# A change to a kernel

A Trainium2 kernel in Tile for eight cores. Each change is traced through the code before it is run; then its result is given, and at the end why.

## The reference

~~~python
import numpy as np
import jax
import jax.numpy as jnp
def _softmax(x, axis=-1):
    return jax.nn.softmax(x, axis=axis)
def _gelu(x):
    return jax.nn.gelu(x, approximate=True)
def _silu(x):
    return jax.nn.silu(x)
def _sigmoid(x):
    return jax.nn.sigmoid(x)
def _layernorm(x, axis=-1, eps=1e-05):
    m = jnp.mean(x, axis=axis, keepdims=True)
    v = jnp.var(x, axis=axis, keepdims=True)
    return (x - m) / jnp.sqrt(v + eps)
def _scatter_add(tgt, idx, src, axis=0):
    return tgt.at[idx].add(src)
def _segment_sum(src, seg, n):
    return jax.ops.segment_sum(src, seg, n)
kernel_name = 'mk_rec_standalone_d1_rec_r8_a6d737'
def setup_float32(seed: int=0):
    np.random.seed(seed)
    _w = jnp.asarray
    def _rec_inputs():
        import jax
        import jax.numpy as jnp
        _rk = jax.random.key(0)
        r_x = -0.000112629 + 1.00026 * jax.random.normal(jax.random.fold_in(_rk, 1), (1024, 50, 300), jnp.float32)
        r_label_embedding = -1.64977e-06 + 0.999867 * jax.random.normal(jax.random.fold_in(_rk, 2), (1024, 200, 300), jnp.float32)
        return (r_x, r_label_embedding)
    r_x, r_label_embedding = _rec_inputs()
    def _L0_rec_setup():
        import jax, jax.numpy as jnp
        import numpy as np
        E, U, C, T, N, B, K = (300, 300, 4, 8, 50, 512, 200)
        P = E * (E - 1) // 2
        PAD = jnp.float32(-2 ** 32 + 1)
        def _attn_pool(x, mask, w_a, b_a, w_b):
            score = jnp.exp((x @ w_a + b_a) @ w_b)
            score = jnp.where(mask == 0, PAD, score)
            p = jax.nn.softmax(score, axis=1)
            return jnp.einsum('bne,bn->be', x, p[..., 0])
        key = jax.random.key(0)
        ks = jax.random.split(key, 20)
        s = 0.02
        return {'x': jax.random.normal(ks[0], (B, N, E), jnp.float32), 'label_embedding': jax.random.normal(ks[1], (B, K, U), jnp.float32), 'w1': jax.random.normal(ks[2], (E, T), jnp.float32) * s, 'b1': jnp.zeros((T,), jnp.float32), 'w2': jax.random.normal(ks[3], (T, 1), jnp.float32) * s, 'w3': jax.random.normal(ks[4], (E, T), jnp.float32) * s, 'b3': jnp.zeros((T,), jnp.float32), 'w4': jax.random.normal(ks[5], (T, 1), jnp.float32) * s, 'w5': jax.random.normal(ks[6], (2 * E, E), jnp.float32) * s, 'b5': jnp.zeros((E,), jnp.float32), 'w6': jax.random.normal(ks[7], (E, E), jnp.float32) * s, 'b6': jnp.zeros((E,), jnp.float32), 'w7': jax.random.normal(ks[8], (P, E), jnp.float32) * s, 'b7': jnp.zeros((E,), jnp.float32), 'w8': jax.random.normal(ks[9], (2 * E, U), jnp.float32) * s, 'b8': jnp.zeros((U,), jnp.float32), 'v': jax.random.uniform(ks[10], (E, C), jnp.float32)}
    _L0_rec_all = _L0_rec_setup()
    _L0_rec_in = {k: v for k, v in _L0_rec_all.items() if k in ('w1', 'b1', 'w2', 'w3', 'b3', 'w4', 'w5', 'b5', 'w6', 'b6', 'w7', 'b7', 'w8', 'b8', 'v')}
    del _L0_rec_all
    return {'r_x': r_x, 'r_label_embedding': r_label_embedding, 'L0_rec_w1': _L0_rec_in['w1'], 'L0_rec_b1': _L0_rec_in['b1'], 'L0_rec_w2': _L0_rec_in['w2'], 'L0_rec_w3': _L0_rec_in['w3'], 'L0_rec_b3': _L0_rec_in['b3'], 'L0_rec_w4': _L0_rec_in['w4'], 'L0_rec_w5': _L0_rec_in['w5'], 'L0_rec_b5': _L0_rec_in['b5'], 'L0_rec_w6': _L0_rec_in['w6'], 'L0_rec_b6': _L0_rec_in['b6'], 'L0_rec_w7': _L0_rec_in['w7'], 'L0_rec_b7': _L0_rec_in['b7'], 'L0_rec_w8': _L0_rec_in['w8'], 'L0_rec_b8': _L0_rec_in['b8'], 'L0_rec_v': _L0_rec_in['v']}
def reference_float32(r_x, r_label_embedding, L0_rec_w1, L0_rec_b1, L0_rec_w2, L0_rec_w3, L0_rec_b3, L0_rec_w4, L0_rec_w5, L0_rec_b5, L0_rec_w6, L0_rec_b6, L0_rec_w7, L0_rec_b7, L0_rec_w8, L0_rec_b8, L0_rec_v):
    import jax
    import jax.numpy as jnp
    def _L0_rec_ref(x, label_embedding, w1, b1, w2, w3, b3, w4, w5, b5, w6, b6, w7, b7, w8, b8, v):
        import jax, jax.numpy as jnp
        import numpy as np
        E, U, C, T, N, B, K = (300, 300, 4, 8, 50, 512, 200)
        P = E * (E - 1) // 2
        PAD = jnp.float32(-2 ** 32 + 1)
        def _attn_pool(x, mask, w_a, b_a, w_b):
            score = jnp.exp((x @ w_a + b_a) @ w_b)
            score = jnp.where(mask == 0, PAD, score)
            p = jax.nn.softmax(score, axis=1)
            return jnp.einsum('bne,bn->be', x, p[..., 0])
        mask = jnp.sign(jnp.sum(jnp.abs(x), axis=2))[..., None]
        q1 = _attn_pool(x, mask, w1, b1, w2)
        q2 = _attn_pool(x, mask, w3, b3, w4)
        h = jnp.concatenate([q1, q2], axis=1) @ w5 + b5
        f6 = h @ w6 + b6
        iu, ju = jnp.triu_indices(E, k=1)
        g = (v @ v.T)[iu, ju]
        cross = h[:, iu] * h[:, ju] * g
        f7 = cross @ w7 + b7
        out8 = jnp.concatenate([f6, f7], axis=1) @ w8 + b8
        return jnp.einsum('bu,bku->bk', out8, label_embedding)
    y = _L0_rec_ref(r_x, r_label_embedding, L0_rec_w1, L0_rec_b1, L0_rec_w2, L0_rec_w3, L0_rec_b3, L0_rec_w4, L0_rec_w5, L0_rec_b5, L0_rec_w6, L0_rec_b6, L0_rec_w7, L0_rec_b7, L0_rec_w8, L0_rec_b8, L0_rec_v)
    return y
_drawn_inputs = setup_float32
def setup_float32(seed=0):
    import zlib
    import numpy as np
    out = dict(_drawn_inputs(seed))
    spreads = {'L0_rec_b1': (0.0, 0.8),
     'L0_rec_b3': (0.0, 0.8),
     'L0_rec_b5': (0.0, 0.1),
     'L0_rec_b6': (0.0, 0.1),
     'L0_rec_b7': (0.0, 0.1),
     'L0_rec_b8': (0.0, 0.1)}
    factors = {'L0_rec_w1': 8.0, 'L0_rec_w2': 8.0, 'L0_rec_w3': 8.0, 'L0_rec_w4': 8.0}
    for name, (base, spread) in spreads.items():
        noise = np.random.default_rng([zlib.crc32(name.encode()), seed]).standard_normal(out[name].shape)
        drawn = base * np.exp(spread * noise) if base else spread * noise
        out[name] = jnp.asarray(drawn.astype(out[name].dtype))
    for name, factor in factors.items():
        out[name] = (out[name] * factor).astype(out[name].dtype)
    return out
def setup_inputs():
    return {k: jnp.asarray(v).astype(jnp.bfloat16) for k, v in setup_float32(0).items()}
def reference(**inputs):
    out = reference_float32(**{k: v.astype(jnp.float32) for k, v in inputs.items()})
    return jax.tree.map(lambda v: v.astype(jnp.bfloat16), out)
~~~

## The kernel

This version passes the check below. Parts that the changes do not touch are left out, as marked.

~~~python
import numpy as np
import ml_dtypes
import concourse.bass as bass
from concourse import mybir
from concourse.masks import make_identity
dt = mybir.dt
BF = dt.bfloat16
F32 = dt.float32
OP = mybir.AluOpType
AF = mybir.ActivationFunctionType
AX = mybir.AxisListType
S8 = ("core_a", "core_b", "hbm")
GROUPS = [list(range(8))]
E = 300
T, R = 6, 8
PAD = -4294967295.0
SPLIT = [(3, 12), (3, 12)] + [(3, 12)] * 3 + [(4, 9), (5, 6), (6, 6)]
PIECES = ((0, 3), (3, 6), (6, 8))
QC = ((0, 1), (2, 3))
def input_shard_spec():
    return {"r_x": (S8, None, None), "r_label_embedding": (S8, None, None)}
def _tables():
    blocks = []
    for jb in range(38):
        lo, hi = 1 + R * jb, min(R * jb + R, 299)
        j0 = min(lo, 292)
        for ib in range(50):
            i0 = T * ib
            if i0 >= hi:
                continue
            blocks.append((i0, j0, lo, hi))
    assert len(blocks) <= 1024
    idx = np.zeros((8, 128, 4 + T), np.int32)
    msk = np.zeros((8, 128, T, R), np.float32)
    for n in range(1024):
        c, p = n % 8, n // 8
        i0, j0, lo, hi = blocks[n] if n < len(blocks) else (0, 1, 1, 0)
        idx[c, p, 0], idx[c, p, 1], idx[c, p, 8], idx[c, p, 9] = i0, j0, E + i0, E + j0
        for a in range(T):
            i = i0 + a
            idx[c, p, 2 + a] = i * (599 - i) // 2 + j0 - i - 1
            for t in range(R):
                j = j0 + t
                if lo <= j <= hi and i < j:
                    msk[c, p, a, t] = 1.0
    assert idx.min() >= 0 and idx[:, :, 2:8].max() + R <= 44850
    return idx, msk
def kernel(tc, ins, outs):
    nc = tc.nc
    x, lab, w7 = ins["r_x"], ins["r_label_embedding"], ins["L0_rec_w7"]
    W = {k: ins["L0_rec_" + k] for k in ("w1", "b1", "w2", "w3", "b3", "w4", "w5", "b5", "w6", "b6", "b7", "w8", "b8", "v")}
# ... lines 52 to 63 left out
        for h in range(2):
            bm_np[16 * (k + 1) * h:16 * (k + 1) * (h + 1), 2 + 2 * k + h] = 1.0
    bm_d = nc.inline_tensor(bm_np, name="half_msk")
    hdr = [nc.dram_tensor(f"h_all{q}", [len(QC[q]), E, 256], BF) for q in range(2)]
    with (
        tc.sbuf_pool(name="const", bufs=1) as cp,
        tc.sbuf_pool(name="work", bufs=2) as wk,
        tc.psum_pool(name="ps", bufs=1) as pp,
    ):
        mine = [cp.tile([16, hi - lo, 200], BF, name=f"mine{lo}") for lo, hi in PIECES]
        every = [nc.dram_tensor(f"res_all{lo}", [8, hi - lo, 16, 200], BF) for lo, hi in PIECES]
        frs = [cp.tile([128, E], BF, name=f"fr{s}") for s in range(8)]
        with (
            tc.collective(
                replica_groups=GROUPS,
                shared_outs=[h[:, :, :] for h in hdr] + [f[:] for f in frs] + [e[:, :, :, :] for e in every],
                sems=11 + len(PIECES),
            ) as cc,
        ):
            _body(tc, nc, cc, cp, wk, pp, x, lab, w7, W, idx_d, msk_d, cst_d, bm_d, hdr, mine, every, frs, outs)
def _body(tc, nc, cc, cp, wk, pp, x, lab, w7, W, idx_d, msk_d, cst_d, bm_d, hdr, mine, every, frs, outs):
    V, A, G, P, SP = nc.vector, nc.scalar, nc.gpsimd, nc.tensor, nc.sync
    big = lambda nm: wk.tile([128, 25, E], BF, name=nm, tag="big", bufs=4)
    def psum(shape, dtype, nm, tag="mm", bufs=3):
        return pp.tile(shape, dtype, name=nm, tag=tag, bufs=bufs)
    xq = []
    def load_x(q, parts):
        xt = big(f"xt{q}")[0:100, 0:16, :]
        for lo, hi in parts:
            d = SP.dma_start(out=xt[:, lo:hi, :], in_=x[32 * q + 2 * lo:32 * q + 2 * hi].rearrange("(g t) n e -> (t n) g e", t=2))
        xq.append(xt)
        return d
    w13 = cp.tile([100, 2, 3, 8], BF, name="w13")
    w24 = cp.tile([128, 2, 8], BF, name="w24")
    b13 = cp.tile([64, 2, 8], BF, name="b13")
    it = cp.tile([128, 4 + T], dt.int32, name="it")
    row = lambda k: W[k].rearrange("t o -> (t o)")[None, :].to_broadcast([128, 8]) if len(W[k].shape) == 2 else W[k][None, :].to_broadcast([128, 8])
    with nc.allow_non_contiguous_dma(reason="small weights"):
        for h, a in enumerate(("w1", "w3")):
            A.dma_start(out=w13[:, h], in_=W[a][:, :].rearrange("(c p) t -> p c t", p=100))
        A.dma_start(out=w24[:, 0], in_=row("w2"))
        load_x(0, ((0, 8), (8, 16)))
        SP.dma_start(out=w24[:, 1], in_=row("w4"))
        load_x(1, ((0, 16),))
        pid = G.partition_id()
        G.dma_start(out=it[:], in_=idx_d[bass.ds(pid, 1), :, :].rearrange("a p n -> (a p) n"))
        for h in range(2):
            for k, a in enumerate((("b1", "w2"), ("b3", "w4"))[h]):
                G.dma_start(out=b13[32 * h:32 * h + 32, k], in_=row(a)[0:32])
    bm = cp.tile([100, 6], F32, name="bm")
    SP.dma_start(out=bm[:], in_=bm_d[:, :])
    w5 = cp.tile([100, 6 * E + 28], BF, name="w5")
    SP.dma_start(out=w5[:, 0:6 * E].rearrange("p (c e) -> p c e", c=6), in_=W["w5"][:, :].rearrange("(c p) e -> p c e", p=100))
    load_x(2, ((0, 16),))
    br = cp.tile([9, 100], BF, name="br")
    for k, b in enumerate(("b5", "b6", "b7")):
        SP.dma_start(out=br[3 * k:3 * k + 3, :], in_=W[b][:].rearrange("(c e) -> c e", c=3))
    load_x(3, ((0, 16),))
    mk = cp.tile([128, T, R], F32, name="mk")
    pid2 = SP.partition_id()
    SP.dma_start(out=mk[:], in_=msk_d[bass.ds(pid2, 1), :, :, :].rearrange("a p n m -> (a p) n m"))
    cs = cp.tile([128, 256], BF, name="cs")
    SP.dma_start(out=cs[:], in_=cst_d[:, :])
    b8 = cp.tile([1, E], BF, name="b8")
    SP.dma_start(out=b8[:], in_=W["b8"][:].rearrange("(o e) -> o e", o=1))
    sel = cs[:, 0:128]
    gat = cs[:, 128:256].rearrange("p (g b) -> p g b", g=8)
    w6 = cp.tile([100, 3, E], BF, name="w6")
    w8 = cp.tile([100, 6, E], BF, name="w8")
    lts = []
    st = {}
    def load_label(s_, gate):
        lt = big(f"lt{s_}")
        for lo, hi in ((0, 13), (13, 25)):
            d = SP.dma_start(out=lt[:, lo:hi, :], in_=lab[16 * s_:16 * (s_ + 1), :, :].rearrange("b (g k) u -> (b g) k u", g=8)[:, lo:hi, :])
            if lo == 0:
                tc.add_manual_dep(d.ins, gate.ins.name, mybir.DependencyInfo(mybir.DependencyClass.Sync, mybir.DependencyReason.DATA), reason="keep the DMA queues short for the exchanges")
        lts.append(lt)
    with tc.manual_schedule():
        warm = cp.tile([128, 256], BF, name="warm")
        V.memset(warm[:], 0.0)
        ones = cp.tile([1, 128], BF, name="ones")
        V.memset(ones[:], 1.0)
        ident = cp.tile([128, 128], BF, name="ident")
        make_identity(nc, ident[:])
        idf = cp.tile([100, 100], F32, name="idf")
        make_identity(nc, idf[:])
        V.memset(w5[:, 6 * E:], 0.0)
        base = cp.tile([128, E], BF, name="base")
        V.memset(base[:], 0.0)
        bTb = cp.tile([100, 3], BF, name="bTb")
        xTs = [cp.tile([100, 828], BF, name=f"xT{k}") for k in range(6)]
        for xT in xTs:
            V.memset(xT[:, 800:], 0.0)
        tl = cp.tile([1, 8], F32, name="tl")
        A.activation(tl[:], ones[0:1, 0:8], AF.Exp)
        scb = psum([128, 64, 2, 2], F32, "scb", "res", 1)
        scs = scb[:]
        pw_ = psum([128, 256], F32, "pwarm", "acc", 2)
        def busy(n):
            for _ in range(n):
                P.matmul(pw_[:], lhsT=warm[:, 0:128], rhs=warm[:, 0:256], start=True, stop=True)
        busy(18)
        def mask_ops(q):
            Q = q // 2
            nf = len(QC[Q])
            xu = xq[q].bitcast(dt.uint16)
            if q == QC[Q][0]:
                st["am", Q] = wk.tile([100, 32], F32, name="am")
                st.setdefault(("zz", Q), None)
                if st["zz", Q] is None:
                    st["zz", Q] = wk.tile([100, 2, 64], F32, name="zz")
            am, zz = st["am", Q], st["zz", Q]
            mm = wk.tile([100, 16, 284], dt.uint16, name="mm", tag="prod")
            flat = mm[:].rearrange("p g n -> p (g n)")
            m1, m2, m3, m4 = [flat[:, 16 * o:16 * (o + n)].rearrange("p (g n) -> p g n", g=16) for o, n in ((0, 150), (150, 76), (226, 38), (264, 20))]
            m1h = [lambda e, g=g: e.tensor_tensor(out=m1[:, g], in0=xu[:, g, 0:150], in1=xu[:, g, 150:300], op=OP.bitwise_or) for g in (slice(0, 8), slice(8, 16))]
            if q != 2:
                m1h[1](G)
            if q == 3:
                m1h[0](G)
            yield
            if q < 3:
                m1h[0](V)
            if q == 2:
                yield
            if q == 2:
                m1h[1](V)
                yield
            V.tensor_tensor(out=m2, in0=m1[:, :, 0:76], in1=m1[:, :, 74:150], op=OP.bitwise_or)
            yield
            V.tensor_tensor(out=m3, in0=m2[:, :, 0:38], in1=m2[:, :, 38:76], op=OP.bitwise_or)
            yield
            V.tensor_tensor(out=m4, in0=m3[:, :, 0:20], in1=m3[:, :, 18:38], op=OP.bitwise_or)
            yield
            V.tensor_scalar(m4, m4, 0x7FFF, None, op0=OP.bitwise_and)
            yield
            o = 16 * (q - QC[Q][0])
            V.tensor_reduce(out=am[:, o:o + 16], in_=m4, axis=AX.X, op=OP.max)
            yield
            if q == QC[Q][-1]:
                n = 16 * nf
                V.tensor_scalar(zz[:, 1, 0:2 * n].rearrange("p (h g) -> p h g", h=2), am[:, None, 0:n].to_broadcast([100, 2, n]), 0.0, PAD, op0=OP.is_equal, op1=OP.mult)
            yield
        def step(gen, n=1):
            for _ in range(n):
                next(gen, None)
        pbds = [cp.tile([100, 4, 144 * len(QC[q])], BF, name=f"pbd{q}") for q in range(2)]
        ms = [mask_ops(q) for q in range(4)]
        for q in range(2):
            V.memset(pbds[q][:], 0.0)
        step(ms[0], 1)
        step(ms[1], 1)
        vi = cp.tile([128, T * 4], BF, name="vi")
        vj = cp.tile([128, R * 4], BF, name="vj")
        off = lambda k: bass.IndirectOffsetOnAxis(ap=it[:, k:k + 1], axis=0)
        G.indirect_dma_start(out=vi[:], out_offset=None, in_=W["v"][:, :], in_offset=off(0))
        G.indirect_dma_start(out=vj[:], out_offset=None, in_=W["v"][:, :], in_offset=off(1))
        wt = [cp.tile([128, R, E], BF, name=f"wt{a}") for a in range(T)]
        def load_w7(a):
            st["w7", a] = G.indirect_dma_start(out=wt[a][:].rearrange("p r e -> p (r e)"), out_offset=None, in_=w7[:, :], in_offset=off(2 + a))
        for a in range(4):
            load_w7(a)
        gp = cp.tile([128, T, R, 4], F32, name="gp")
        sela = cp.tile([128, 128, 8], BF, name="sela")
        gg = cp.tile([128, T, R], F32, name="gg")
        def pair_tables():
            vj4 = vj[:].rearrange("p (r c) -> p r c", c=4)
            for a in range(T):
                G.tensor_tensor(out=gp[:, a], in0=vj4, in1=vi[:, None, a * 4:(a + 1) * 4].to_broadcast([128, R, 4]), op=OP.mult)
        def make_sela():
            st["sela"] = G.tensor_copy(sela[:], ident[:, :, None].to_broadcast([128, 128, 8]))
        def pair_g():
            V.tensor_reduce(out=gg[:], in_=gp[:], axis=AX.X, op=OP.add)
            V.tensor_tensor(out=gg[:], in0=gg[:], in1=mk[:], op=OP.mult)
        todo = {0: [], 1: [], 2: []}
        for a_ in range(T):
            for t_ in range(R):
                todo[2 if (a_, t_) in ((4, 5), (5, 1), (5, 5)) else 1 if t_ in (3, 4, 6) or (a_, t_) == (4, 1) else 0].append((a_, t_))
        def scale(eng, n):
            for _ in range(min(n, len(todo[eng]))):
                a, t = todo[eng].pop(0)
                o, sc = wt[a][:, t, :], gg[:, a, t:t + 1]
                if eng == 2:
                    G.tensor_scalar(o, o, sc, None, op0=OP.mult)
                elif eng == 1:
                    A.activation(o, o, AF.Copy, scale=sc)
                else:
                    V.tensor_scalar(o, o, sc, None, op0=OP.mult)
        wab = cp.tile([100, 3, 2, 2], BF, name="wab")
        bz = cp.tile([64, 1], F32, name="bz")
        bT = cp.tile([100, 9], F32, name="bT")
        def score_weights():
            wp = cp.tile([100, 3, 2, 8], F32, name="wp")
            ws = cp.tile([100, 3, 2], F32, name="ws")
            V.tensor_tensor(out=wp[:], in0=w13[:].rearrange("p h c t -> p c h t"), in1=w24[0:100, None].to_broadcast([100, 3, 2, 8]), op=OP.mult)
            V.tensor_reduce(out=ws[:], in_=wp[:], axis=AX.X, op=OP.add)
            V.tensor_copy(wab[:, :, :, 0], ws[:])
            V.tensor_tensor(out=wab[:, :, :, 1], in0=ws[:], in1=wab[:, :, :, 0], op=OP.subtract)
        def score_bias():
            bp = cp.tile([64, 8], F32, name="bp")
            V.tensor_tensor_reduce(out=bp[:], in0=b13[:, 0], in1=b13[:, 1], scale=1.0, scalar=0.0, op0=OP.mult, op1=OP.add, accum_out=bz[:])
        def bias_T():
            pbt = psum([100, 9], BF, "pbt")
            P.transpose(pbt[:], br[:], ident[0:9, 0:9])
            V.tensor_copy(bT[:], pbt[:])
            V.tensor_copy(bTb[:], pbt[:, 6:9])
        def tr(u, cs_=range(3)):
            q, hf = u // 2, u % 2
            for c in cs_:
                pt = psum([100, 8, 100], BF, "pt", *(("acc", 2) if c == 1 else ("tp", 2)))
                if c == 2:
                    busy(2)
                for g in range(8):
                    P.transpose(pt[:, g, :], xq[q][:, 8 * hf + g, c * 100:(c + 1) * 100], ident[0:100, 0:100])
                xT = xTs[3 * hf + c][:, 0:800].rearrange("p (g m) -> p g m", g=8)
                if c == 1 and u not in (2, 3):
                    V.tensor_copy(xT, pt[:])
                else:
                    A.copy(xT, pt[:])
        def score(u):
            for g in range(8):
                for c in range(3):
                    P.matmul(scs[:, 8 * u + g], lhsT=xTs[3 * (u % 2) + c][:, g * 100:g * 100 + 128], rhs=wab[:, c].rearrange("p h l -> p (h l)"), start=(c == 0), stop=(c == 2), skip_group_check=True)
        def zsum(Q):
            n = 16 * len(QC[Q])
            if ("zz", Q) not in st:
                st["zz", Q] = wk.tile([100, 2, 64], F32, name="zz")
            V.tensor_reduce(out=st["zz", Q][:, 0, 0:2 * n].rearrange("p (h g) -> p g h", h=2), in_=scs[0:100, 16 * QC[Q][0]:16 * QC[Q][0] + n], axis=AX.X, op=OP.add)
        def z0(Q):
            nf = len(QC[Q])
            n = 32 * nf
            zz = st["zz", Q]
            zt = psum([64, 2, 100], F32, "zt")
            for k in range(2):
                P.transpose(zt[0:n, k, :], zz[:, k, 0:n], idf[:])
            s = wk.tile([64, 100], F32, name="s")
            A.activation(s[0:n], zt[0:n, 0, :], AF.Exp, bias=bz[0:n])
            st["s", Q] = s, zt
        def z1(Q):
            n = 32 * len(QC[Q])
            s, zt = st["s", Q]
            s2 = wk.tile([64, 2, 50], F32, name="s2")
            nm = wk.tile([64, 2], F32, name="nm")
            for t in range(2):
                V.tensor_tensor_reduce(out=s2[0:n, t], in0=zt[0:n, 1, 50 * t:50 * t + 50], in1=s[0:n, 50 * t:50 * t + 50], scale=-1.0, scalar=3.0e38, op0=OP.add, op1=OP.min, accum_out=nm[0:n, t:t + 1])
            pe = wk.tile([64, 2, 50], F32, name="pe")
            sm = wk.tile([64, 2], F32, name="sm")
            for t in range(2):
                A.activation(pe[0:n, t, :], s2[0:n, t], AF.Exp, scale=-1.0, bias=nm[0:n, t:t + 1], accum_out=sm[0:n, t:t + 1])
            st["pe", Q] = pe, sm
        def z2(Q):
            n = 32 * len(QC[Q])
            pe, sm = st["pe", Q]
            rs = wk.tile([64, 2], F32, name="rs")
            V.reciprocal(rs[0:n], sm[0:n])
            pb = wk.tile([64, 2, 50], BF, name="pb")
            V.tensor_tensor(out=pb[0:n], in0=pe[0:n], in1=rs[0:n, :, None].to_broadcast([n, 2, 50]), op=OP.mult)
            st["pb", Q] = pb
        def z3(Q):
            nf = len(QC[Q])
            n = 32 * nf
            pb = st["pb", Q]
            ptr = psum([100, 64], BF, "ptr")
            P.transpose(ptr[:, 0:n], pb[0:n].rearrange("p t n -> p (t n)"), ident[0:n, 0:n])
            pv = pbds[Q][:].rearrange("p j (i x) -> p j i x", x=36)
            for t in range(2):
                V.tensor_scalar(pv[:, :, :, 2 * t:2 * t + 2], ptr[:, 0:n].rearrange("p (h j i) -> p j i h", h=2, j=4), bm[:, t:t + 1], None, op0=OP.mult)
        def pool_q(Q):
            ni = 4 * len(QC[Q])
            pq = psum([128, E], F32, "pq")
            for i in range(ni):
                for j in range(4):
                    g = ni * j + i
                    P.matmul(pq[32 * j:32 * j + 32, :], lhsT=pbds[Q][:, j, 32 * i:32 * i + 32], rhs=xq[QC[Q][g // 16]][:, g % 16, :], start=(i == 0), stop=(i == ni - 1), tile_position=(0, 32 * j), skip_group_check=True)
            qs = wk.tile([128, E], BF, name="qs")
            A.copy(qs[:], pq[:])
            st["qs", Q] = qs
        def q_tr(Q):
            nf = len(QC[Q])
            qs = st["qs", Q]
            pt = psum([100, 3, 128], BF, "qt")
            for c in range(3):
                P.transpose(pt[:, c, :], qs[:, c * 100:(c + 1) * 100], ident[:])
            qT = wk.tile([100, 2, 3, 64], BF, name="qT")
            pv = pt[:].rearrange("p c (j y h) -> p h c j y", j=4, h=2)
            for h in range(2):
                V.tensor_copy(qT[:, h, :, 0:32 * nf].rearrange("p c (j y) -> p c j y", j=4), pv[:, h, :, :, 0:8 * nf])
            st["qT", Q] = qT
        hTs = [cp.tile([100, 3, 64], BF, name=f"hT{h}") for h in range(2)]
        def dense_h(Q, mid=lambda: None):
            dense_mm(Q)
            dense_out(Q, mid)
        def dense_mm(Q):
            n = 32 * len(QC[Q])
            qT = st["qT", Q]
            ph = st["ph", Q] = psum([128, 3, 64], F32, "ph")
            for c in range(3):
                for k in range(6):
                    P.matmul(ph[:, c, 0:n], lhsT=w5[:, k * E + c * 100:k * E + c * 100 + 128], rhs=qT[:, k // 3, k % 3, 0:n], start=(k == 0), stop=(k == 5))
        def dense_out(Q, mid=lambda: None):
            nf = len(QC[Q])
            n = 32 * nf
            ph = st["ph", Q]
            hq = cp.tile([100, nf, 3, 32], BF, name=f"hq{Q}")
            V.tensor_tensor(out=hq[:].rearrange("p f c b -> p c f b"), in0=ph[0:100, :, 0:n].rearrange("p c (f b) -> p c f b", f=nf), in1=bT[:, 0:3, None, None].to_broadcast([100, 3, nf, 32]), op=OP.add)
            inc = cc.remote_dma_broadcast_einops(hdr[Q][:, :, :].rearrange("f (c p) (r b) -> f c p r b", c=3, r=8), hq[:], remote_sem=cc.sems[Q], repeat="R p f c b -> S f c p R b")
            mid()
            cc.wait_inc(cc.sems[Q], inc, acquire=[hdr[Q][:, :, :]])
            st["hq", Q] = hq
            if Q == 0:
                h_copy(Q)
        def h_copy(Q):
            nf = len(QC[Q])
            n = 32 * nf
            A.copy(hTs[Q][:, :, 0:n].rearrange("p c (f b) -> p f c b", f=nf), st["hq", Q][:])
        hab = {}
        def expand(k):
            src = hdr[k // 2][:, :, :].rearrange("f e n -> (f e) n")
            ha = cp.tile([128, T, 256], BF, name=f"ha{k}")
            hb = cp.tile([128, R, 256], BF, name=f"hb{k}")
            o = (8, 9) if k % 2 else (0, 1)
            st["ha", k] = G.indirect_dma_start(out=ha[:].rearrange("p t b -> p (t b)"), out_offset=None, in_=src, in_offset=off(o[0]))
            st["hb", k] = G.indirect_dma_start(out=hb[:].rearrange("p t b -> p (t b)"), out_offset=None, in_=src, in_offset=off(o[1]))
            hab[k] = ha, hb
        xas = {}
        def make_xa(s_, a):
            q, hf = s_ // 2, s_ % 2
            ha, hb = hab[q]
            xa = wk.tile([128, R, 128], BF, name="xa", bufs=8)
            bv = hb[:].rearrange("p t (r f b) -> p t r f b", r=8, f=2)[:, :, :, hf, :]
            av = ha[:].rearrange("p t (r f b) -> p t r f b", r=8, f=2)[:, :, :, hf, :]
            V.tensor_tensor(out=xa[:].rearrange("p t (r b) -> p t r b", r=8), in0=bv, in1=av[:, a:a + 1].to_broadcast([128, R, 8, 16]), op=OP.mult)
            xas[s_, a] = xa
        tr(0)
        score_weights()
        tr(1)
        step(ms[0], 2)
        score(0)
        tr(2)
        step(ms[0], 5)
        score(1)
        tr(3)
        step(ms[1], 2)
        score(2)
        tr(4, (0,))
        step(ms[1], 5)
        score(3)
        zsum(0)
        tr(4, (2,))
        busy(6)
        step(ms[2], 1)
        score_bias()
        z0(0)
        z1(0)
        tr(4, (1,))
        tr(5, (0,))
        z2(0)
        step(ms[2], 1)
        busy(6)
        z3(0)
        bias_T()
        step(ms[2], 1)
        tr(5, (1,))
        pool_q(0)
        step(ms[2], 2)
        score(4)
        q_tr(0)
        step(ms[2], 2)
        tr(5, (2,))
        pair_tables()
        step(ms[3], 1)
        dense_mm(0)
        dense_out(0)
        step(ms[2], 2)
        score(5)
        expand(0)
        for a in range(4, T):
            load_w7(a)
        expand(1)
        tr(6, (0, 1))
        pair_g()
        tr(6, (2,))
        scale(0, 5)
        tr(7, (0,))
        scale(1, 1)
        score(6)
        scale(0, 5)
        busy(2)
        tr(7, (1, 2))
        scale(1, 2)
        scale(0, 5)
        busy(2)
        score(7)
        scale(1, 6)
        scale(2, 3)
        busy(12)
        scale(0, 5)
        make_xa(0, 0)
        def cross_mm(s_, a):
            if a == 0:
                st["pf", s_] = psum([128, E], F32, "pf", "acc", 2)
            for t in range(R):
                st["cm", s_, a] = P.matmul(st["pf", s_][:], lhsT=xas[s_, a][:, t, :], rhs=wt[a][:, t, :], start=(a == 0 and t == 0), stop=(a == T - 1 and t == R - 1))
        def send_f(s_):
            fs = wk.tile([128, E], BF, name="fs")
            A.copy(fs[:], st["pf", s_][:])
            sem = cc.sems[3 + s_]
            inc = cc.remote_dma_broadcast_einops(frs[s_][:], fs[:], remote_sem=sem, rearrange="R (S b) e -> S (R b) e")
            cc.wait_inc(sem, inc, acquire=[frs[s_][:]])
        def base_bias():
            pbo = psum([1, E], F32, "pbo")
            for c in range(3):
                P.matmul(pbo[:], lhsT=bTb[:, c:c + 1], rhs=w8[:, 3 + c, :], start=(c == 0), stop=(c == 2))
            bo = cp.tile([1, E], BF, name="bo")
            V.tensor_tensor(out=bo[:], in0=pbo[:], in1=b8[:], op=OP.add)
            st["bo"] = bo
        def make_base(h):
            f6 = cp.tile([100, 3, 64], BF, name=f"f6{h}")
            pf6 = psum([100, 3, 64], F32, "pf6")
            for c in range(3):
                for k in range(3):
                    P.matmul(pf6[:, c, :], lhsT=w6[:, k, c * 100:(c + 1) * 100], rhs=hTs[h][:, k, :], start=(k == 0), stop=(k == 2))
            V.tensor_tensor(out=f6[:], in0=pf6[:], in1=bT[:, 3:6, None].to_broadcast([100, 3, 64]), op=OP.add)
            st["f6", h] = f6
        def make_base2(h):
            f6 = st["f6", h]
            pbt_ = psum([128, E], F32, "pbase")
            pb = pbt_[64 * h:64 * h + 64, :]
            kw = dict(tile_position=(0, 64 * h), skip_group_check=True)
            for c in range(3):
                P.matmul(pb, lhsT=f6[:, c, :], rhs=w8[:, c, :], start=(c == 0), stop=False, **kw)
            P.matmul(pb, lhsT=ones[:, 0:64], rhs=st["bo"][:], start=False, stop=True, **kw)
            A.copy(base[64 * h:64 * h + 64], pb)
        def out8_a(s_):
            pT = psum([100, 3, 128], F32, "pT")
            for c in range(3):
                P.matmul(pT[:, c, :], lhsT=frs[s_][:, c * 100:(c + 1) * 100], rhs=sel, start=True, stop=True)
            f7 = wk.tile([100, 3, 128], BF, name="f7")
            st["f7i", s_] = A.copy(f7[:], pT[:])
            st["f7", s_] = f7
        def out8_b(s_):
            f7 = st["f7", s_]
            po = psum([128, E], F32, "po")
            P.matmul(po[:], lhsT=sela[:, 16 * s_:16 * s_ + 16, :].rearrange("p b g -> p (b g)"), rhs=base[:], start=True, stop=False)
            for c in range(3):
                P.matmul(po[:], lhsT=f7[:, c, :], rhs=w8[:, 3 + c, :], start=False, stop=(c == 2))
            ob = wk.tile([128, E], BF, name="ob")
            A.copy(ob[:], po[:])
            st["ob", s_] = ob
            st["rr", s_] = wk.tile([128, 25], F32, name="rr", bufs=4)
            st["prod", s_] = wk.tile([128, 16, E], BF, name="prod", tag="prod")
        def lab_pool(s_, lo, hi):
            lt, ob, prod = lts[s_], st["ob", s_], st["prod", s_]
            NA, NP = SPLIT[s_]
            ks = list(range(NA, NA + NP, 2))
            if hi < 9:
                ks = ks[:len(ks) // 2]
            elif lo:
                ks = ks[len(ks) // 2:]
            for k in ks:
                n = min(2, NA + NP - k)
                st["lp", s_, lo] = G.tensor_tensor(out=prod[:, k:k + n, :], in0=lt[:, k:k + n, :], in1=ob[:, None, :].to_broadcast([128, n, E]), op=OP.mult)
        def lab_mul(s_):
            lt, ob, prod = lts[s_], st["ob", s_], st["prod", s_]
            NA = SPLIT[s_][0]
            V.tensor_tensor(out=prod[:, 0:NA, :], in0=lt[:, 0:NA, :], in1=ob[:, None, :].to_broadcast([128, NA, E]), op=OP.mult)
        def lab_ttr(s_, lo, hi):
            lt, ob, rr = lts[s_], st["ob", s_], st["rr", s_]
            for k in range(max(25 - hi, sum(SPLIT[s_])), 25 - lo):
                junk = wk.tile([128, E], BF, name="junk")
                V.tensor_tensor_reduce(out=junk[:], in0=lt[:, k, :], in1=ob[:], scale=1.0, scalar=0.0, op0=OP.mult, op1=OP.add, accum_out=rr[:, k:k + 1])
        def lab_acc(s_, lo, hi):
            prod, rr = st["prod", s_], st["rr", s_]
            for k in range(lo, min(hi, sum(SPLIT[s_]))):
                junk2 = wk.tile([128, E], BF, name="junk2")
                A.activation(junk2[:], prod[:, k, :], AF.Copy, accum_out=rr[:, k:k + 1])
        def fold_v(s_, lo, hi):
            lt, ob = lts[s_], st["ob", s_]
            V.tensor_tensor(out=lt[:, lo:hi, :], in0=lt[:, lo:hi, :], in1=ob[:, None, :].to_broadcast([128, hi - lo, E]), op=OP.mult)
        def fold_g(s_, lo, hi):
            lt, ob = lts[s_], st["ob", s_]
            for k in range(lo, hi, 2):
                n = min(2, hi - k)
                G.tensor_tensor(out=lt[:, k:k + n, :], in0=lt[:, k:k + n, :], in1=ob[:, None, :].to_broadcast([128, n, E]), op=OP.mult)
        def fold_p(s_, lo, hi, w=15):
            lt = lts[s_]
            pz = psum([128, hi - lo, w], F32, "pz", "tp", 2)
            for c in range(0, E, w):
                P.matmul(pz[:], lhsT=ident[:], rhs=lt[:, lo:hi, c:c + w], start=(c == 0), stop=(c + w == E))
            return pz
        def fold_r(s_, lo, hi, pz):
            with nc.allow_low_precision("rounded once, as the other results are"):
                V.tensor_reduce(out=st["rr", s_][:, lo:hi], in_=pz[:], axis=AX.X, op=OP.add)
        def fold_a(s_, lo, hi):
            lt, rr = lts[s_], st["rr", s_]
            for k in range(lo, hi):
                junk2 = wk.tile([128, E], BF, name="junk2")
                A.activation(junk2[:], lt[:, k, :], AF.Copy, accum_out=rr[:, k:k + 1])
        def fold_t(s_, lo, hi):
            lt, ob, rr = lts[s_], st["ob", s_], st["rr", s_]
            for k in range(lo, hi):
                junk = wk.tile([128, E], BF, name="junk")
                V.tensor_tensor_reduce(out=junk[:], in0=lt[:, k, :], in1=ob[:], scale=1.0, scalar=0.0, op0=OP.mult, op1=OP.add, accum_out=rr[:, k:k + 1])
        def fin_a(s_):
            rb = wk.tile([128, 25], BF, name="rb")
            V.tensor_copy(rb[:], st["rr", s_][:])
            st["rb", s_] = rb
        def fin_b(s_):
            rb = st["rb", s_]
            pres = psum([16, 200], F32, "pres", "res", 1)
            st["pres", s_] = pres
            for g in range(8):
                P.matmul(pres[:, g * 25:(g + 1) * 25], lhsT=gat[:, g, :], rhs=rb[:], start=True, stop=True)
        def fin_c(s_):
            pres = st["pres", s_]
            for i, (lo, hi) in enumerate(PIECES):
                if lo <= s_ < hi:
                    A.copy(mine[i][:, s_ - lo, :], pres[:])
                if s_ == hi - 1:
                    sem = cc.sems[11 + i]
                    inc = cc.remote_dma_broadcast_einops(every[i][:, :, :, :], mine[i][:], remote_sem=sem, repeat="R p s f -> S R s p f")
                    cc.wait_inc(sem, inc, acquire=[every[i][:, :, :, :]])
                    SP.dma_start(out=outs[0][:, :].rearrange("(r s p) k -> r s (p k)", p=16, s=8)[:, lo:hi, :], in_=every[i][:, :, :, :].rearrange("r s p k -> r s (p k)"))
        make_xa(0, 1)
        hooks = {}
        for w_, k in ((w6, "w6"), (w8, "w8")):
            d = SP.dma_start(out=w_[:], in_=W[k][:, :].rearrange("(c p) e -> p c e", p=100))
            tc.add_manual_dep(d.ins, st["ha", 0].ins.name, mybir.DependencyInfo(mybir.DependencyClass.Sync, mybir.DependencyReason.DATA), reason="behind the first exchange")
        def hook(s_, a):
            def add(fn):
                hooks[s_, a] = fn
            return add
        @hook(0, 0)
        def _():
            scale(1, 3)
            make_xa(0, 2)
            make_xa(0, 3)
        @hook(0, 1)
        def _():
            scale(0, 3)
            scale(1, 4)
            make_xa(0, 4)
        @hook(0, 2)
        def _():
            scale(0, 3)
            scale(1, 3)
            make_xa(0, 5)
            load_label(0, st["ha", 1])
        @hook(0, 3)
        def _():
            step(ms[3], 8)
            zsum(1)
        @hook(0, 4)
        def _():
            base_bias()
        @hook(0, 5)
        def _():
            z0(1)
        @hook(1, 0)
        def _():
            z1(1)
            z2(1)
            make_base(0)
        @hook(1, 1)
        def _():
            z3(1)
            make_base2(0)
        @hook(1, 2)
        def _():
            pool_q(1)
        @hook(1, 3)
        def _():
            q_tr(1)
        @hook(1, 4)
        def _():
            dense_h(1)
        @hook(2, 2)
        def _():
            h_copy(1)
        @hook(3, 0)
        def _():
            make_base(1)
        @hook(4, 0)
        def _():
            make_base2(1)
        for s_ in range(8):
            nx = s_ + 1 < 8
            for a in range(T):
                cross_mm(s_, a)
                hooks.get((s_, a), lambda: None)()
                if a == 0:
                    if s_ >= 3:
                        fin_a(s_ - 3)
                    if s_ >= 2:
                        lab_ttr(s_ - 2, 6, 25)
                        lab_acc(s_ - 2, 4, 9)
                if a == 3 and s_ >= 3:
                    fin_b(s_ - 3)
                if nx and s_ == 0:
                    if a == 4:
                        make_xa(1, 0)
                    if a == 5:
                        for k in range(1, 4):
                            make_xa(1, k)
                elif s_ == 1 and a == 0:
                    make_xa(1, 4)
                    make_xa(1, 5)
                if s_ == 3:
                    if a >= 2 and a < 5:
                        make_xa(4, 2 * a - 4)
                        make_xa(4, 2 * a - 3)
# ... lines 676 to 719 left out
        def busy2(n):
            for _ in range(n):
                P.matmul(pv_[:], lhsT=warm[:, 0:128], rhs=warm[:, 0:256], start=True, stop=True)
# ... lines 723 to 759 left out
~~~

## The check

Each version is built for the chip and then run in the instruction-level simulator with its race detector on. The run must end, and the outputs must be finite and agree with the reference within bounds. A version can fail by a data race, a semaphore race, a deadlock, NaN or inf, wrong values, a read of memory that it has not written, or a refusal by the build. The simulator fills memory that was never written with NaN and refuses most reads of bytes that still belong to an earlier tile. Tile gives a tile its slot at its first write; tiles of one tag take their slots in the order in which the code first writes them, while other ready work may be reordered; a deadlock over slots is found when the kernel is built.

## Change 1, to the kernel above

~~~diff
--- before.py
+++ after.py
@@ -16,7 +16,7 @@
 PAD = -4294967295.0
 SPLIT = [(3, 12), (3, 12)] + [(3, 12)] * 3 + [(4, 9), (5, 6), (6, 6)]
 PIECES = ((0, 3), (3, 6), (6, 8))
-QC = ((0, 1), (2, 3))
+QC = ((0,), (1,), (2, 3))
 def input_shard_spec():
     return {"r_x": (S8, None, None), "r_label_embedding": (S8, None, None)}
 def _tables():
@@ -64,7 +64,7 @@
         for h in range(2):
             bm_np[16 * (k + 1) * h:16 * (k + 1) * (h + 1), 2 + 2 * k + h] = 1.0
     bm_d = nc.inline_tensor(bm_np, name="half_msk")
-    hdr = [nc.dram_tensor(f"h_all{q}", [len(QC[q]), E, 256], BF) for q in range(2)]
+    hdr = [nc.dram_tensor(f"h_all{q}", [len(QC[q]), E, 256], BF) for q in range(3)]
     with (
         tc.sbuf_pool(name="const", bufs=1) as cp,
         tc.sbuf_pool(name="work", bufs=2) as wk,
@@ -96,6 +96,7 @@
     w13 = cp.tile([100, 2, 3, 8], BF, name="w13")
     w24 = cp.tile([128, 2, 8], BF, name="w24")
     b13 = cp.tile([64, 2, 8], BF, name="b13")
+    b13s = cp.tile([32, 2, 8], BF, name="b13s")
     it = cp.tile([128, 4 + T], dt.int32, name="it")
     row = lambda k: W[k].rearrange("t o -> (t o)")[None, :].to_broadcast([128, 8]) if len(W[k].shape) == 2 else W[k][None, :].to_broadcast([128, 8])
     with nc.allow_non_contiguous_dma(reason="small weights"):
@@ -105,6 +106,9 @@
         load_x(0, ((0, 8), (8, 16)))
         SP.dma_start(out=w24[:, 1], in_=row("w4"))
         load_x(1, ((0, 16),))
+        for h in range(2):
+            for k, a in enumerate((("b1", "w2"), ("b3", "w4"))[h]):
+                SP.dma_start(out=b13s[16 * h:16 * h + 16, k], in_=row(a)[0:16])
         pid = G.partition_id()
         G.dma_start(out=it[:], in_=idx_d[bass.ds(pid, 1), :, :].rearrange("a p n -> (a p) n"))
         for h in range(2):
@@ -165,7 +169,7 @@
                 P.matmul(pw_[:], lhsT=warm[:, 0:128], rhs=warm[:, 0:256], start=True, stop=True)
         busy(18)
         def mask_ops(q):
-            Q = q // 2
+            Q = min(q, 2)
             nf = len(QC[Q])
             xu = xq[q].bitcast(dt.uint16)
             if q == QC[Q][0]:
@@ -178,19 +182,14 @@
             flat = mm[:].rearrange("p g n -> p (g n)")
             m1, m2, m3, m4 = [flat[:, 16 * o:16 * (o + n)].rearrange("p (g n) -> p g n", g=16) for o, n in ((0, 150), (150, 76), (226, 38), (264, 20))]
             m1h = [lambda e, g=g: e.tensor_tensor(out=m1[:, g], in0=xu[:, g, 0:150], in1=xu[:, g, 150:300], op=OP.bitwise_or) for g in (slice(0, 8), slice(8, 16))]
-            if q != 2:
-                m1h[1](G)
-            if q == 3:
+            m1h[1](G)
+            if q > 1:
                 m1h[0](G)
-            yield
-            if q < 3:
+            else:
+                yield
                 m1h[0](V)
-            if q == 2:
                 yield
-            if q == 2:
-                m1h[1](V)
-                yield
-            V.tensor_tensor(out=m2, in0=m1[:, :, 0:76], in1=m1[:, :, 74:150], op=OP.bitwise_or)
+            (G if q > 1 else V).tensor_tensor(out=m2, in0=m1[:, :, 0:76], in1=m1[:, :, 74:150], op=OP.bitwise_or)
             yield
             V.tensor_tensor(out=m3, in0=m2[:, :, 0:38], in1=m2[:, :, 38:76], op=OP.bitwise_or)
             yield
@@ -208,9 +207,9 @@
         def step(gen, n=1):
             for _ in range(n):
                 next(gen, None)
-        pbds = [cp.tile([100, 4, 144 * len(QC[q])], BF, name=f"pbd{q}") for q in range(2)]
+        pbds = [cp.tile([100, 4, 144 * len(QC[q])], BF, name=f"pbd{q}") for q in range(3)]
         ms = [mask_ops(q) for q in range(4)]
-        for q in range(2):
+        for q in range(3):
             V.memset(pbds[q][:], 0.0)
         step(ms[0], 1)
         step(ms[1], 1)
@@ -222,7 +221,7 @@
         wt = [cp.tile([128, R, E], BF, name=f"wt{a}") for a in range(T)]
         def load_w7(a):
             st["w7", a] = G.indirect_dma_start(out=wt[a][:].rearrange("p r e -> p (r e)"), out_offset=None, in_=w7[:, :], in_offset=off(2 + a))
-        for a in range(4):
+        for a in range(2):
             load_w7(a)
         gp = cp.tile([128, T, R, 4], F32, name="gp")
         sela = cp.tile([128, 128, 8], BF, name="sela")
@@ -239,7 +238,7 @@
         todo = {0: [], 1: [], 2: []}
         for a_ in range(T):
             for t_ in range(R):
-                todo[2 if (a_, t_) in ((4, 5), (5, 1), (5, 5)) else 1 if t_ in (3, 4, 6) or (a_, t_) == (4, 1) else 0].append((a_, t_))
+                todo[1 if t_ in (3, 4, 6) or (a_, t_) in ((2, 1), (3, 1), (3, 5), (4, 1), (4, 5), (5, 1), (5, 5)) else 0].append((a_, t_))
         def scale(eng, n):
             for _ in range(min(n, len(todo[eng]))):
                 a, t = todo[eng].pop(0)
@@ -252,6 +251,7 @@
                     V.tensor_scalar(o, o, sc, None, op0=OP.mult)
         wab = cp.tile([100, 3, 2, 2], BF, name="wab")
         bz = cp.tile([64, 1], F32, name="bz")
+        bzs = cp.tile([32, 1], F32, name="bzs")
         bT = cp.tile([100, 9], F32, name="bT")
         def score_weights():
             wp = cp.tile([100, 3, 2, 8], F32, name="wp")
@@ -261,6 +261,9 @@
             V.tensor_copy(wab[:, :, :, 0], ws[:])
             V.tensor_tensor(out=wab[:, :, :, 1], in0=ws[:], in1=wab[:, :, :, 0], op=OP.subtract)
         def score_bias():
+            bps = cp.tile([32, 8], F32, name="bps")
+            V.tensor_tensor_reduce(out=bps[:], in0=b13s[:, 0], in1=b13s[:, 1], scale=1.0, scalar=0.0, op0=OP.mult, op1=OP.add, accum_out=bzs[:])
+        def score_bias2():
             bp = cp.tile([64, 8], F32, name="bp")
             V.tensor_tensor_reduce(out=bp[:], in0=b13[:, 0], in1=b13[:, 1], scale=1.0, scalar=0.0, op0=OP.mult, op1=OP.add, accum_out=bz[:])
         def bias_T():
@@ -271,13 +274,13 @@
         def tr(u, cs_=range(3)):
             q, hf = u // 2, u % 2
             for c in cs_:
-                pt = psum([100, 8, 100], BF, "pt", *(("acc", 2) if c == 1 else ("tp", 2)))
-                if c == 2:
+                pt = psum([100, 8, 100], BF, "pt", *(("acc", 2) if c == 1 and u < 6 else ("tp", 2)))
+                if c == 2 and u < 6:
                     busy(2)
                 for g in range(8):
                     P.transpose(pt[:, g, :], xq[q][:, 8 * hf + g, c * 100:(c + 1) * 100], ident[0:100, 0:100])
                 xT = xTs[3 * hf + c][:, 0:800].rearrange("p (g m) -> p g m", g=8)
-                if c == 1 and u not in (2, 3):
+                if c == 1 and u not in (2, 3, 4, 6, 7):
                     V.tensor_copy(xT, pt[:])
                 else:
                     A.copy(xT, pt[:])
@@ -298,7 +301,7 @@
             for k in range(2):
                 P.transpose(zt[0:n, k, :], zz[:, k, 0:n], idf[:])
             s = wk.tile([64, 100], F32, name="s")
-            A.activation(s[0:n], zt[0:n, 0, :], AF.Exp, bias=bz[0:n])
+            A.activation(s[0:n], zt[0:n, 0, :], AF.Exp, bias=(bz if Q == 2 else bzs)[0:n])
             st["s", Q] = s, zt
         def z1(Q):
             n = 32 * len(QC[Q])
@@ -371,18 +374,17 @@
             mid()
             cc.wait_inc(cc.sems[Q], inc, acquire=[hdr[Q][:, :, :]])
             st["hq", Q] = hq
-            if Q == 0:
-                h_copy(Q)
         def h_copy(Q):
             nf = len(QC[Q])
             n = 32 * nf
-            A.copy(hTs[Q][:, :, 0:n].rearrange("p c (f b) -> p f c b", f=nf), st["hq", Q][:])
+            o = 32 * (QC[Q][0] % 2)
+            A.copy(hTs[QC[Q][0] // 2][:, :, o:o + n].rearrange("p c (f b) -> p f c b", f=nf), st["hq", Q][:])
         hab = {}
         def expand(k):
-            src = hdr[k // 2][:, :, :].rearrange("f e n -> (f e) n")
+            src = hdr[min(k, 2)][:, :, :].rearrange("f e n -> (f e) n")
             ha = cp.tile([128, T, 256], BF, name=f"ha{k}")
             hb = cp.tile([128, R, 256], BF, name=f"hb{k}")
-            o = (8, 9) if k % 2 else (0, 1)
+            o = (8, 9) if k == 3 else (0, 1)
             st["ha", k] = G.indirect_dma_start(out=ha[:].rearrange("p t b -> p (t b)"), out_offset=None, in_=src, in_offset=off(o[0]))
             st["hb", k] = G.indirect_dma_start(out=hb[:].rearrange("p t b -> p (t b)"), out_offset=None, in_=src, in_offset=off(o[1]))
             hab[k] = ha, hb
@@ -397,68 +399,66 @@
             xas[s_, a] = xa
         tr(0)
         score_weights()
+        pair_tables()
         tr(1)
         step(ms[0], 2)
         score(0)
-        tr(2)
-        step(ms[0], 5)
+        tr(2, (0, 1))
+        step(ms[0], 2)
         score(1)
-        tr(3)
-        step(ms[1], 2)
-        score(2)
-        tr(4, (0,))
-        step(ms[1], 5)
-        score(3)
+        tr(2, (2,))
+        step(ms[0], 3)
         zsum(0)
-        tr(4, (2,))
-        busy(6)
-        step(ms[2], 1)
         score_bias()
+        busy(4)
         z0(0)
         z1(0)
-        tr(4, (1,))
-        tr(5, (0,))
+        tr(3, (0,))
+        step(ms[1], 1)
+        busy(6)
         z2(0)
-        step(ms[2], 1)
-        busy(6)
+        tr(3, (1,))
         z3(0)
+        step(ms[1], 1)
+        score(2)
         bias_T()
-        step(ms[2], 1)
-        tr(5, (1,))
         pool_q(0)
-        step(ms[2], 2)
-        score(4)
+        busy(3)
         q_tr(0)
-        step(ms[2], 2)
-        tr(5, (2,))
-        pair_tables()
-        step(ms[3], 1)
+        tr(3, (2,))
         dense_mm(0)
         dense_out(0)
-        step(ms[2], 2)
+        load_w7(2)
+        expand(0)
+        for a in range(3, T):
+            load_w7(a)
+        step(ms[1], 4)
+        score(3)
+        pair_g()
+        zsum(1)
+        tr(4, (0,))
+        z0(1)
+        z1(1)
+        scale(0, 3)
+        tr(4, (1, 2))
+        z2(1)
+        tr(5, (0,))
+        scale(1, 2)
+        z3(1)
+        score(4)
+        scale(0, 2)
+        pool_q(1)
+        tr(5, (1,))
+        q_tr(1)
+        scale(1, 1)
+        tr(5, (2,))
+        scale(0, 5)
+        dense_mm(1)
+        dense_out(1)
+        scale(1, 3)
         score(5)
-        expand(0)
-        for a in range(4, T):
-            load_w7(a)
         expand(1)
-        tr(6, (0, 1))
-        pair_g()
-        tr(6, (2,))
-        scale(0, 5)
-        tr(7, (0,))
-        scale(1, 1)
-        score(6)
-        scale(0, 5)
-        busy(2)
-        tr(7, (1, 2))
-        scale(1, 2)
-        scale(0, 5)
-        busy(2)
-        score(7)
-        scale(1, 6)
-        scale(2, 3)
-        busy(12)
-        scale(0, 5)
+        busy(8)
         make_xa(0, 0)
         def cross_mm(s_, a):
             if a == 0:
@@ -596,53 +596,69 @@
             return add
         @hook(0, 0)
         def _():
-            scale(1, 3)
+            scale(0, 4)
+            scale(1, 4)
+            step(ms[2], 1)
             make_xa(0, 2)
+            tr(6, (0, 1))
+        @hook(0, 1)
+        def _():
+            scale(0, 3)
+            scale(1, 5)
             make_xa(0, 3)
-        @hook(0, 1)
+            tr(6, (2,))
+        @hook(0, 2)
         def _():
             scale(0, 3)
-            scale(1, 4)
+            scale(1, 5)
             make_xa(0, 4)
-        @hook(0, 2)
-        def _():
-            scale(0, 3)
-            scale(1, 3)
-            make_xa(0, 5)
+            tr(7, (0,))
+            score(6)
             load_label(0, st["ha", 1])
         @hook(0, 3)
         def _():
+            scale(0, 3)
+            scale(1, 5)
+            make_xa(0, 5)
+            h_copy(0)
+            h_copy(1)
+            tr(7, (1, 2))
+        @hook(0, 4)
+        def _():
+            base_bias()
+            score(7)
+            step(ms[2], 1)
+        @hook(0, 5)
+        def _():
+            step(ms[2], 4)
+            step(ms[3], 1)
+            zsum(2)
+        @hook(1, 0)
+        def _():
             step(ms[3], 8)
-            zsum(1)
-        @hook(0, 4)
-        def _():
-            base_bias()
-        @hook(0, 5)
-        def _():
-            z0(1)
-        @hook(1, 0)
-        def _():
-            z1(1)
-            z2(1)
+            score_bias2()
+            z0(2)
             make_base(0)
         @hook(1, 1)
         def _():
-            z3(1)
+            z1(2)
+            z2(2)
             make_base2(0)
         @hook(1, 2)
         def _():
-            pool_q(1)
-        @hook(1, 3)
-        def _():
-            q_tr(1)
+            z3(2)
         @hook(1, 4)
         def _():
-            dense_h(1)
-        @hook(2, 2)
-        def _():
-            h_copy(1)
+            pool_q(2)
+        @hook(1, 5)
+        def _():
+            q_tr(2)
+        @hook(2, 1)
+        def _():
+            dense_h(2)
         @hook(3, 0)
         def _():
+            h_copy(2)
             make_base(1)
         @hook(4, 0)
         def _():
~~~

### Trace

1. Hunks in order.
- `QC = ((0,), (1,), (2, 3))`: three exchange groups, with 1, 1 and 2 x-tiles.
- `hdr`: three DRAM buffers, [1,300,256], [1,300,256] and [2,300,256].
- `b13s` [32,2,8]: new, with four SP loads.
- `mask_ops`: `Q = min(q, 2)`. The yields move; for q > 1, both m1 halves and m2 go to G.
- `pbds`: three tiles, widths 144, 144 and 288.
- `load_w7`: two up front. `todo`: no G share.
- `bzs` [32,1], `score_bias`, `score_bias2`: separate biases for 32 and 64 rows.
- `tr`: for u >= 6 all chunks use tag "tp" and no `busy`. More copies go to A.
- `z0` picks `bz` or `bzs`. `h_copy` leaves `dense_out` and gains offset `o`. `expand` uses `hdr[min(k, 2)]`.
- The straight-line schedule and the hooks are rewritten.

2. Semaphores: can three groups collide with another use? `cc.sems[Q]` takes 0, 1, 2. `send_f` takes `3 + s_`, which is 3 to 10, and the pieces take 11 to 13. The count is `11 + len(PIECES)` = 14. Index 2 was idle, so each exchange has its own semaphore.

3. Shapes for a single-tile group: nf = 1, n = 32 in z0 to z3. `pbds[0]` is 144 = 4 x 36, so `(i x)` with x=36 gives i=4. `ptr[:, 0:32]` as `(h j i)` with h=2, j=4 gives i=4. `pool_q` has ni=4, g = 4j+i from 0 to 15, and `QC[Q][g // 16]` stays at index 0. The last lhsT is columns 96:128, inside 144. `q_tr` takes 8 of the 16 y values per j, giving 32 columns of qT. All agree.

4. `expand`: k=0 and k=1 read `hdr[0]` and `hdr[1]` with index columns 0 and 1, rows up to 299 of 300. k=2 uses the same columns of `hdr[2]`; k=3 uses columns 8 and 9, which hold E + i0 and E + j0, inside 600 rows. The row ranges fit.

5. `h_copy`: Q=0 writes `hTs[0][:, :, 0:32]`, Q=1 has o = 32 and writes 32:64, Q=2 has o = 0 and n = 64 in `hTs[1]`. `make_base(0)` in hook (1,0) follows both copies in hook (0,3). `h_copy(2)` comes directly before `make_base(1)` in hook (3,0). Every byte has a writer first.

6. Biases: `b13s` rows 16h to 16h+16 match the (h g) order of 32 rows. `score_bias()` precedes `z0(0)`. `score_bias2()` precedes `z0(2)` in hook (1,0). Operands are SBUF reads on V, legal, and `bzs[0:32]` is fully written.

7. w7 scaling. `todo[1]` holds 18 + 7 = 25 entries; calls are 2+1+3+4+5+5+5 = 25. `todo[0]` holds 23; calls are 3+2+5+4+3+3+3 = 23. Before `cross_mm(0, 0)`, 10 V and 6 A entries are done: rows a=0 and a=1 complete. Hook (0,0) adds (2,0),(2,2),(2,5),(2,7) and (2,1),(2,3),(2,4),(2,6), before `cross_mm(0, 2)`. Hooks (0,1), (0,2), (0,3) do a=3, 4, 5 likewise. No row is multiplied unscaled.

8. `make_xa(0, k)`: 0 and 1 before the loop, then 2, 3, 4, 5 in hooks (0,0) to (0,3), each ahead of its `cross_mm`. For "acc" (2 slots), `pwarm` is last used by `busy(8)` before `pf`, and tr(6), tr(7) stay off "acc" and off `busy`. The old `pbd` total of 4·288·2 columns equals 4·(144+144+288), so growth there is nil.

9. The generators: does each `mask_ops` run to its end? For q <= 1 the yields close these pieces:
- 1: `m1h[1](G)`
- 2: `m1h[0](V)`
- 3: m2
- 4: m3
- 5: m4
- 6: the AND
- 7: `tensor_reduce` into `am`
- 8: the last piece, `V.tensor_scalar(zz[:, 1, 0:2 * n]..., OP.mult)`.

Eight `next` calls are needed. Before the change, `m1h[0](V)` and m2 shared one piece for these q, so seven were enough and `1 + 2 + 5` covered them.

10. Counting calls. ms[0]: 1 + 2 + 2 + 3 = 8, so its mask is written before `zsum(0)`. ms[2] has six pieces (m1 and m2 in the first): 1 + 1 + 4 = 6. ms[3]: 1 + 8, enough.

ms[1]: the initial `step(ms[1], 1)`, one after `tr(3, (0,))`, one after `z3(0)`, and `step(ms[1], 4)` after the w7 loads: 1 + 1 + 1 + 4 = 7. The printed hooks step only ms[2] and ms[3]. Left-out lines of the tail come after `z0(1)` in program order and cannot fill the gap.

11. Does the missing eighth piece matter? For q = 1, Q = 1 and `QC[1][-1]` = 1, so q = 1 is the last tile of its group; in the old grouping this was also the piece carrying the mask for (0, 1). Here `zz[:, 1, 0:32]` of Q = 1 would be written only by that piece. `zsum(1)` writes only `st["zz", Q][:, 0, ...]`.

12. Who else could have written those bytes? `zz` is `wk.tile([100, 2, 64], F32, name="zz")` in a pool with `bufs=2`. Q = 0 has the first slot; Q = 1 takes the second, not used before. No memset covers it, and Q = 2 writes only later, in the hooks. So half k = 1 of the Q = 1 tile is memory never written, filled with NaN.

13. The reader: `z0(1)` runs `for k in range(2): P.transpose(zt[0:n, k, :], zz[:, k, 0:n], idf[:])`. For k = 1 it reads `zz[:, 1, 0:32]`, 100 partitions by 32 columns of NaN. The Trainium skill describes the PE transpose as a matmul with the data and an identity; here the transpose carries the NaN to `zt[:, 1, :]`. `z1(1)` then adds it to `s` and takes the minimum; `pe`, `sm`, `pb` inherit it, then `pbds[1]`, `pool_q(1)`, `hq1` and the second exchange. No operation on the path from `s2` to `pe`, `sm` and `pb` replaces NaN by a finite value.

14. The neighbouring `am` for q = 1 is written at piece 7 and merely goes unread. The `mm` buffer (tag "prod", 2 slots) has its readers done at piece 7, so ms[2] obtains its slot; no slot deadlock comes from the unfinished generator.

15. Weighing. Semaphores, shapes, scaling and bases close. The pad mask of the second group is never computed, since ms[1] is advanced seven times and needs eight, and `z0(1)` reads that half on every schedule. The tile is partly written, and the fault is expected to show as the NaN fill travelling through `zt`; a report as a read of unwritten memory is the near alternative. The forecast is NaN on the way, at the transpose in `z0(1)` or just behind it.

Verdict before the run: it produces NaN or inf (chance of passing: 4 in 100).

### Result

The version produced NaN or inf.

~~~text
concourse.bass_interp.WorkerFailure: Worker process crashed during simulation: 1 (exit code 1), 2 (exit code 1), 3 (exit code 1), 4 (exit code 1), 5 (exit code 1), 6 (exit code 1), 7 (exit code 1), 8 (exit code 1)
Worker 1 raised bass_rust.NonfiniteError: zt_633 has 1600 nan elements, 100%
(The other workers' errors are in this exception's `raised`, and on stderr.)
~~~

## Trying a fix

Steps 10 to 13 found this: ms[1] gets seven of eight pieces. The 1600 NaN elements of zt_633, 100%, match one z1(1) operand, zt[0:32, 1, 50*t:50*t+50], 32 times 50. The eighth piece must precede z0(1); the other generators reach their ends.

~~~diff
--- before.py
+++ after.py
@@ -433,5 +433,5 @@
         for a in range(3, T):
             load_w7(a)
-        step(ms[1], 4)
+        step(ms[1], 5)
         score(3)
         pair_g()
~~~

ms[1] now advances 1 + 1 + 1 + 5 = 8 times, so V writes zz[:, 1, 0:32] from the finished am before z0(1) transposes it. No tile or slot is added. The run stopped early, so a later fault may be hidden: the left-out lines likely place expand(2), which has to follow dense_h(2) in hook (2, 1), and hold further PSUM uses. The printed counts and shapes agree, which favours a pass. Chance of passing: 88 in 100.

The patched version was refused by the build.

~~~text
(TensorTensor: I-227)Source Kernel "test_kernel:timed_kernel"File "kernel.py",line 184 [ERROR] [NCC_EBIR039] Integer operation bitwise_or with dtype uint16 not supported on Pool engine - This operation/dtype combination is not supported on Pool engine. Bitwise ops (and, or, xor, not) are only supported on DVE for 32-bit integers. abs_value_int is a unary op and not valid for TensorTensor.
~~~

### A second try, on top of the first

The message no longer names zt_633. The version that failed with it had the same Pool calls and still reached the simulator, so the first cause likely held. The build refuses bitwise_or on uint16 at Pool. Counted from the hunk headers, line 184 is the m1h lambda, whose engine is its argument. G reaches it through m1h[1](G) for every q and through m1h[0](G) for q > 1. The change extends both to q = 2, where V did the work before, and gives m2 the same operation on G through "(G if q > 1 else V)". Calls for the other q were already there; the message does not say which q I-227 belongs to. All three bitwise_or lines therefore need the Vector engine, with no yield moved, so the corrected piece count stands.

~~~diff
--- before.py
+++ after.py
@@ -183,12 +183,12 @@
             m1, m2, m3, m4 = [flat[:, 16 * o:16 * (o + n)].rearrange("p (g n) -> p g n", g=16) for o, n in ((0, 150), (150, 76), (226, 38), (264, 20))]
             m1h = [lambda e, g=g: e.tensor_tensor(out=m1[:, g], in0=xu[:, g, 0:150], in1=xu[:, g, 150:300], op=OP.bitwise_or) for g in (slice(0, 8), slice(8, 16))]
-            m1h[1](G)
+            m1h[1](V)
             if q > 1:
-                m1h[0](G)
+                m1h[0](V)
             else:
                 yield
                 m1h[0](V)
                 yield
-            (G if q > 1 else V).tensor_tensor(out=m2, in0=m1[:, :, 0:76], in1=m1[:, :, 74:150], op=OP.bitwise_or)
+            V.tensor_tensor(out=m2, in0=m1[:, :, 0:76], in1=m1[:, :, 74:150], op=OP.bitwise_or)
             yield
             V.tensor_tensor(out=m3, in0=m2[:, :, 0:38], in1=m2[:, :, 38:76], op=OP.bitwise_or)
~~~

No printed bitwise operation stays on Pool, and the ones already on V show its form in use. V now waits early for x-tiles 0 and 1, whose loads depend on nothing on V, so no cycle arises; slots of tag prod keep their order. Piece counts stay 8, 8, 6 and 9 calls. The remaining risk is a second build rule about uint16, or a fault in a left-out line, which leaves a pass likely. Chance of passing: 80 in 100.

The patched version passed the check.

The run confirms both patches together; it was not run on a chip. The eighth call cures the missing mask. The second patch moves to V the three calls that ran a `bitwise_or` on G; those of m3 and m4 were on V already. It gives up the change's Pool work for q = 2 and 3 and the original's for q = 0, 1 and 3. None of the three was tested alone. The original kernel passed with `m1h[1](G)` for q = 0, 1 and 3, so the runs leave open why the refusal came only here. The second forecast's risk in left-out lines was a guess.

## Why change 1 failed

The rule that decides the first fault is the check's: memory that was never written holds NaN. The missing write is the code's. Before the change `m1h[0](V)` and m2 shared one piece, so q = 1 had seven pieces, and 1 + 2 + 5 = 8 calls ran them all, with one to spare.

The second rule is the build's, as its message states it: `bitwise_or` on uint16 is not supported on Pool. Nothing in the original kernel's lines protected it from that rule, since it too called `m1h[1](G)`, and it is given as passing. The rule therefore rests on the message alone.

On a chip (not run) the code would harm too: leftover SBUF bytes would be added to the second group's scores as its mask, so the result is right only if those bytes happen to act as zero.

The trace in hindsight. Steps 9 to 13 decided the first fault: eight pieces, seven calls, and a reader of the unwritten half. The result settles the doubt in step 15 between NaN and a refused read of unwritten memory, and the report falls, likely, behind the transpose, which step 15 covered with "or just behind it". Step 10 mentions the left-out tail but excludes it by program order, so nothing rests on it. Step 1 noted the move of q > 1 to G, but no step asked whether Pool takes that operation on uint16. The refusal showed once the eighth call was in. The patched version keeps the three groups and passes.

To carry over. When a change moves `yield` lines in a generator advanced by hand, recount the pieces for each argument against the `step` calls made before the first reader of what the last piece writes.
